# Moving the attention residual from GpSimd to VectorE, transposing router logits by halves inside the shared-expert matmuls, reordering router and shared-expert work on VectorE, and reusing the expert index on TensorE

A Trainium2 kernel in raw Bass, reviewed for correctness before it was run.

## The reference

~~~python
import numpy as np
import jax
import jax.numpy as jnp
def _softmax(x, axis=-1):
    return jax.nn.softmax(x, axis=axis)
def _gelu(x):
    return jax.nn.gelu(x, approximate=True)
def _silu(x):
    return jax.nn.silu(x)
def _sigmoid(x):
    return jax.nn.sigmoid(x)
def _layernorm(x, axis=-1, eps=1e-05):
    m = jnp.mean(x, axis=axis, keepdims=True)
    v = jnp.var(x, axis=axis, keepdims=True)
    return (x - m) / jnp.sqrt(v + eps)
def _scatter_add(tgt, idx, src, axis=0):
    return tgt.at[idx].add(src)
def _segment_sum(src, seg, n):
    return jax.ops.segment_sum(src, seg, n)
kernel_name = 'mk_flamingo_gated_d1_seqx_r8_5054a7'
def setup_inputs(seed: int=0):
    np.random.seed(seed)
    _w = jnp.asarray
    def _rec_inputs():
        import jax
        import jax.numpy as jnp
        _rk = jax.random.key(seed)
        x = 7.22e-05 + 1 * jax.random.normal(jax.random.fold_in(_rk, 1), (8, 128, 512), jnp.float32)
        _lenS = 128 - jax.random.randint(jax.random.fold_in(_rk, 7), (8,), 0, max(1, 128 // 4) + 1, jnp.int32)
        _lenS2 = 128 - jax.random.randint(jax.random.fold_in(_rk, 8), (8,), 0, max(1, 128 // 4) + 1, jnp.int32)
        _ctx_4096P = jax.random.normal(jax.random.fold_in(_rk, 11), (8, 16, 512), jnp.float32)
        _ctx_4096c = jax.random.dirichlet(jax.random.fold_in(_rk, 511), 0.3 * jnp.ones((16,), jnp.float32), (8, 128))
        _ctx_4096t = jnp.einsum('bsk,bkd->bsd', _ctx_4096c, _ctx_4096P)
        _ctx_4096t = _ctx_4096t * jax.lax.rsqrt(jnp.mean(jnp.square(_ctx_4096t)) + 1e-12) * 0.953939
        ctx_4096 = 4.13588e-05 + 0.999923 * (_ctx_4096t + 0.3 * jax.random.normal(jax.random.fold_in(_rk, 611), (8, 128, 512), jnp.float32))
        _validS = jnp.arange(128)[None, :] < _lenS[:, None]
        _validS2 = jnp.arange(128)[None, :] < _lenS2[:, None]
        _causal = jnp.tril(jnp.ones((128, 128), dtype=bool))
        mask_BxSxS2_bk0 = jnp.logical_not(jnp.broadcast_to(_validS2[:, None, :], (8, 128, 128)))
        _g = jax.random.normal(jax.random.fold_in(_rk, 9001), (2, 1), jnp.float32)
        _g = jnp.sign(_g) * jnp.maximum(jnp.abs(_g), 1.0) + (_g == 0) * 1.0
        g_xattn = _g[0]
        g_ffn = _g[1]
        return (x, ctx_4096, mask_BxSxS2_bk0, g_xattn, g_ffn)
    x, ctx_4096, mask_BxSxS2_bk0, g_xattn, g_ffn = _rec_inputs()
    def _L0_xattn_setup():
        import jax, jax.numpy as jnp
        import numpy as np
        B, LQ, LK, D, H, DH = (2, 128, 128, 512, 32, 128)
        EPS = 1e-05
        def _rmsnorm(x, weight):
            var = jnp.mean(jnp.square(x), axis=-1, keepdims=True)
            return x * jax.lax.rsqrt(var + EPS) * weight
        key = jax.random.key(seed)
        ks = jax.random.split(key, 8)
        scale = 0.02
        return {'hidden_states': jax.random.normal(ks[0], (B, LQ, D), jnp.float32), 'key_value_states': jax.random.normal(ks[1], (B, LK, D), jnp.float32), 'attention_mask': jax.random.randint(ks[2], (B, LQ, LK), 0, 2) > 0, 'position_bias': jax.random.normal(ks[3], (H, LQ, LK), jnp.float32), 'ln_weight': jnp.ones((D,), jnp.float32), 'w_q': jax.random.normal(ks[4], (H * DH, D), jnp.float32) * scale, 'w_k': jax.random.normal(ks[5], (H * DH, D), jnp.float32) * scale, 'w_v': jax.random.normal(ks[6], (H * DH, D), jnp.float32) * scale, 'w_out': jax.random.normal(ks[7], (D, H * DH), jnp.float32) * scale}
    _L0_xattn_all = _L0_xattn_setup()
    _L0_xattn_in = {k: v for k, v in _L0_xattn_all.items() if k in ('position_bias', 'ln_weight', 'w_q', 'w_k', 'w_v', 'w_out')}
    del _L0_xattn_all
    def _L0_ffn_setup():
        import jax, jax.numpy as jnp
        import numpy as np
        DIM = 512
        INTER = 128
        E = 16
        GROUPS = 4
        LIM = 2
        K = 2
        SHARED_INTER = 2 * INTER
        SCALE = 1.0
        key = jax.random.key(seed)
        ks = jax.random.split(key, 16)
        def n(k, shape, s=0.02):
            return jax.random.normal(k, shape, jnp.float32) * s
        return {'x': jax.random.normal(ks[0], (1, 256, DIM), jnp.float32), 'router_w': n(ks[1], (DIM, E)), 'router_b': n(ks[2], (E,)), 'router_bias': n(ks[3], (E,), 1.0), 'ew1': n(ks[4], (E, DIM, INTER)), 'eb1': n(ks[5], (E, INTER)), 'ew2': n(ks[6], (E, DIM, INTER)), 'eb2': n(ks[7], (E, INTER)), 'ew3': n(ks[8], (E, INTER, DIM)), 'eb3': n(ks[9], (E, DIM)), 'sw1': n(ks[10], (DIM, SHARED_INTER)), 'sb1': n(ks[11], (SHARED_INTER,)), 'sw2': n(ks[12], (DIM, SHARED_INTER)), 'sb2': n(ks[13], (SHARED_INTER,)), 'sw3': n(ks[14], (SHARED_INTER, DIM)), 'sb3': n(ks[15], (DIM,))}
    _L0_ffn_all = _L0_ffn_setup()
    _L0_ffn_in = {k: v for k, v in _L0_ffn_all.items() if k in ('router_w', 'router_b', 'router_bias', 'ew1', 'eb1', 'ew2', 'eb2', 'ew3', 'eb3', 'sw1', 'sb1', 'sw2', 'sb2', 'sw3', 'sb3')}
    del _L0_ffn_all
    return {'x': x, 'ctx_4096': ctx_4096, 'mask_BxSxS2_bk0': mask_BxSxS2_bk0, 'g_xattn': g_xattn, 'g_ffn': g_ffn, 'L0_xattn_position_bias': _L0_xattn_in['position_bias'], 'L0_xattn_ln_weight': _L0_xattn_in['ln_weight'], 'L0_xattn_w_q': _L0_xattn_in['w_q'], 'L0_xattn_w_k': _L0_xattn_in['w_k'], 'L0_xattn_w_v': _L0_xattn_in['w_v'], 'L0_xattn_w_out': _L0_xattn_in['w_out'], 'L0_ffn_router_w': _L0_ffn_in['router_w'], 'L0_ffn_router_b': _L0_ffn_in['router_b'], 'L0_ffn_router_bias': _L0_ffn_in['router_bias'], 'L0_ffn_ew1': _L0_ffn_in['ew1'], 'L0_ffn_eb1': _L0_ffn_in['eb1'], 'L0_ffn_ew2': _L0_ffn_in['ew2'], 'L0_ffn_eb2': _L0_ffn_in['eb2'], 'L0_ffn_ew3': _L0_ffn_in['ew3'], 'L0_ffn_eb3': _L0_ffn_in['eb3'], 'L0_ffn_sw1': _L0_ffn_in['sw1'], 'L0_ffn_sb1': _L0_ffn_in['sb1'], 'L0_ffn_sw2': _L0_ffn_in['sw2'], 'L0_ffn_sb2': _L0_ffn_in['sb2'], 'L0_ffn_sw3': _L0_ffn_in['sw3'], 'L0_ffn_sb3': _L0_ffn_in['sb3']}
def reference(x, ctx_4096, mask_BxSxS2_bk0, g_xattn, g_ffn, L0_xattn_position_bias, L0_xattn_ln_weight, L0_xattn_w_q, L0_xattn_w_k, L0_xattn_w_v, L0_xattn_w_out, L0_ffn_router_w, L0_ffn_router_b, L0_ffn_router_bias, L0_ffn_ew1, L0_ffn_eb1, L0_ffn_ew2, L0_ffn_eb2, L0_ffn_ew3, L0_ffn_eb3, L0_ffn_sw1, L0_ffn_sb1, L0_ffn_sw2, L0_ffn_sb2, L0_ffn_sw3, L0_ffn_sb3):
    import jax
    import jax.numpy as jnp
    def _L0_xattn_ref(hidden_states, key_value_states, attention_mask, position_bias, ln_weight, w_q, w_k, w_v, w_out):
        import jax, jax.numpy as jnp
        import numpy as np
        B, LQ, LK, D, H, DH = (2, 128, 128, 512, 32, 128)
        EPS = 1e-05
        def _rmsnorm(x, weight):
            var = jnp.mean(jnp.square(x), axis=-1, keepdims=True)
            return x * jax.lax.rsqrt(var + EPS) * weight
        x = _rmsnorm(hidden_states, ln_weight)
        b, lq, _ = x.shape
        lk = key_value_states.shape[1]
        h_q = (x @ w_q.T).reshape(b, lq, H, DH)
        h_k = (key_value_states @ w_k.T).reshape(b, lk, H, DH)
        h_v = (key_value_states @ w_v.T).reshape(b, lk, H, DH)
        score = jnp.einsum('bqhd,bkhd->bhqk', h_q, h_k)
        score = score + position_bias[None]
        m = attention_mask[:, None]
        score = jnp.where(m, score, -jnp.inf)
        score = jax.nn.softmax(score, axis=-1)
        score = jnp.where(m, score, 0.0)
        attn = jnp.einsum('bhqk,bkhd->bqhd', score, h_v).reshape(b, lq, H * DH)
        out = attn @ w_out.T
        return hidden_states + out
    def _L0_ffn_ref(x, router_w, router_b, router_bias, ew1, eb1, ew2, eb2, ew3, eb3, sw1, sb1, sw2, sb2, sw3, sb3):
        import jax, jax.numpy as jnp
        import numpy as np
        DIM = 512
        INTER = 128
        E = 16
        GROUPS = 4
        LIM = 2
        K = 2
        SHARED_INTER = 2 * INTER
        SCALE = 1.0
        shape = x.shape
        xt = x.reshape(-1, DIM)
        T = xt.shape[0]
        logits = xt @ router_w + router_b
        scores = jax.nn.softmax(logits.astype(jnp.float32), axis=-1) + router_bias
        g = scores.reshape(T, GROUPS, E // GROUPS)
        _, gidx = jax.lax.top_k(g.max(axis=-1), LIM)
        keep = jnp.zeros((T, GROUPS), bool).at[jnp.arange(T)[:, None], gidx].set(True)
        masked = jnp.where(keep[:, :, None], g, -jnp.inf).reshape(T, E)
        _, idx = jax.lax.top_k(masked, K)
        vals = (jnp.take_along_axis(scores, idx, axis=1) * SCALE).astype(x.dtype)
        gate = jnp.zeros((T, E), x.dtype).at[jnp.arange(T)[:, None], idx].add(vals)
        def step(y, p):
            w1, b1, w2, b2, w3, b3, ge = p
            h = jax.nn.silu(xt @ w1 + b1) * (xt @ w2 + b2)
            return (y + ge[:, None] * (h @ w3 + b3), None)
        y, _ = jax.lax.scan(step, jnp.zeros_like(xt), (ew1, eb1, ew2, eb2, ew3, eb3, gate.T))
        z = jax.nn.silu(xt @ sw1 + sb1) * (xt @ sw2 + sb2) @ sw3 + sb3
        return (y + z).reshape(shape)
    x = x + jnp.tanh(g_xattn[0]) * _L0_xattn_ref(_layernorm(x, axis=-1), ctx_4096, mask_BxSxS2_bk0, L0_xattn_position_bias, L0_xattn_ln_weight, L0_xattn_w_q, L0_xattn_w_k, L0_xattn_w_v, L0_xattn_w_out)
    x = x + jnp.tanh(g_ffn[0]) * _L0_ffn_ref(_layernorm(x, axis=-1), L0_ffn_router_w, L0_ffn_router_b, L0_ffn_router_bias, L0_ffn_ew1, L0_ffn_eb1, L0_ffn_ew2, L0_ffn_eb2, L0_ffn_ew3, L0_ffn_eb3, L0_ffn_sw1, L0_ffn_sb1, L0_ffn_sw2, L0_ffn_sb2, L0_ffn_sw3, L0_ffn_sb3)
    return x
_drawn_inputs = setup_inputs
def setup_inputs(seed=0):
    import zlib
    import numpy as np
    out = dict(_drawn_inputs(seed))
    spreads = {'L0_xattn_ln_weight': (1.0, 0.537)}
    factors = {'L0_ffn_router_w': 25.632,
     'L0_ffn_router_b': 200.0,
     'L0_ffn_eb1': 37.328,
     'L0_ffn_eb2': 37.029,
     'L0_ffn_sw1': 3.157,
     'L0_ffn_sb1': 8.0,
     'L0_ffn_sw2': 3.073,
     'L0_ffn_sb2': 8.0,
     'L0_ffn_sw3': 3.085,
     'L0_ffn_sb3': 5.416}
    for name, (base, spread) in spreads.items():
        noise = np.random.default_rng([zlib.crc32(name.encode()), seed]).standard_normal(out[name].shape)
        drawn = base * np.exp(spread * noise) if base else spread * noise
        out[name] = jnp.asarray(drawn.astype(out[name].dtype))
    for name, factor in factors.items():
        out[name] = (out[name] * factor).astype(out[name].dtype)
    return out
~~~

## The kernel before

This version passed the check below.

Parts that the change does not touch are left out, as marked.

~~~python
from contextlib import ExitStack
import concourse.bass as bass
from concourse import mybir
F32 = mybir.dt.float32
F32R = mybir.dt.float32r
I32 = mybir.dt.int32
U8 = mybir.dt.uint8
ALU = mybir.AluOpType
ACT = mybir.ActivationFunctionType
AX = mybir.AxisListType
P = 128
B = 8
D = 512
C = D // P
T = B * P
H = 32
G = 4
NG = H // G
HALF = T // 2
BH = B // 2
E = 16
EG = 4
EM = E // EG
SH = 2
TOP = 2
NB = (TOP * T + E * (P - 1)) // P
NS = NB + 1
assert NS == H
POOL_ADDS = 6
GP = 32
W12 = 2 * C * P
EPS = 1e-5
BIG = 1e30
# ... lines 34 to 36 left out
def build(nc, x, ctxT, mask, gains, pbias, lnw, wqk, wv, wo, sw12, sw3, ew12, eb12, ew3, rw, rb, b3, out):
    with ExitStack() as stack:
# ... lines 39 to 139 left out
        cursor = [at_qk]
        def two(name, cols):
            at, cursor[0] = cursor[0], cursor[0] + 2 * cols * 4
            return [place(f"{name}{n}", [P, cols], F32, at + n * cols * 4) for n in range(2)]
# ... lines 144 to 185 left out
        def bank(name):
            return stack.enter_context(nc.psum_tensor(name, [P, D], F32))
# ... lines 188 to 195 left out
        x_slots = nc.dram_tensor("x_slots", (NS * P, D), F32, kind="Internal").ap()
        y_slots = nc.dram_tensor("y_slots", (NS * P, D), F32, kind="Internal").ap()
        x_slot_blocks = x_slots.rearrange("(b p) d -> b p d", p=P)
        y_slot_blocks = y_slots.rearrange("(b p) d -> b p d", p=P)
        def sem(name):
            return stack.enter_context(nc.semaphore(name))
# ... lines 202 to 210 left out
        xb_in = [sem("xb_in0"), sem("xb_in1")]
        bias_b_in = [sem("bias_b_in0"), sem("bias_b_in1")]
        cleared, scattered = sem("cleared"), sem("scattered")
        y_stored = [sem("y_stored0"), sem("y_stored1")]
        y_pick_in = [sem(f"y_pick_in{t}") for t in range(B)]
        ctx_hi_done, ctx_split = sem("ctx_hi_done"), sem("ctx_split")
        wqk_hi_done, wqk_split = sem("wqk_hi_done"), sem("wqk_split")
        wv_hi_done, wv_split = sem("wv_hi_done"), sem("wv_split")
        wo_hi_done, wo_split = sem("wo_hi_done"), sem("wo_split")
        w12_hi_done, w12_split = sem("w12_hi_done"), sem("w12_split")
        w3_hi_done, w3_split = sem("w3_hi_done"), sem("w3_split")
        rw_split = sem("rw_split")
        x_normed, acc_scaled, residual_added, shift_ready, logits_copied, logitsT_psum = map(
            sem, ("x_normed", "acc_scaled", "residual_added", "shift_ready", "logits_copied", "logitsT_psum"))
        ident_done, mask_done, gain_done = sem("ident_done"), sem("mask_done"), sem("gain_done")
        rank_done, rms_ready, ln_ready = map(sem, ("rank_done", "rms_ready", "ln_ready"))
        var_ready, rstd_ready, half_done = sem("var_ready"), sem("rstd_ready"), sem("half_done")
        xn_ready, xT_psum, xT_hi_done, xT_split = map(sem, ("xn_ready", "xT_psum", "xT_hi_done", "xT_split"))
        qk_psum, qk_sbuf, v_psum, v_sbuf = map(sem, ("qk_psum", "qk_sbuf", "v_psum", "v_sbuf"))
        o_psum, o_added = sem("o_psum"), sem("o_added")
        bias_ready, score_psum, score_biased, max_done, exp_done = map(
            sem, ("bias_ready", "score_psum", "score_biased", "max_done", "exp_done"))
        row_scaled = sem("row_scaled")
        probs_ready, pT_psum, pT_sbuf, attn_psum, attn_hi_done, attn_split = map(
            sem, ("probs_ready", "pT_psum", "pT_sbuf", "attn_psum", "attn_hi_done", "attn_split"))
        logits_psum, logits_read, router_in, router_exp, gates_done = map(
# ... lines 237 to 262 left out
        def _(sp):
# ... lines 264 to 266 left out
            for t in range(B):
                sp.dma_start(acc[:, t], x[t]).then_inc(x_in[t], 16)
            sp.dma_start(wqk_raw[:, 0], wqk[0]).then_inc(wqk_in[0], 16)
            def load_step(g, j, first):
# ... lines 271 to 288 left out
            with sp.Fori(1, NG) as g:
                for j in range(G):
                    load_step(g, j, False)
            sp.wait_ge(v_psum, B * NG)
            sp.dma_start(x_res[:], x.rearrange("t p d -> p t d")).then_inc(x_res_in, 16)
            sp.wait_ge(attn_psum, 2 * H)
            for n in range(SH):
                sp.dma_start(w12_raw[n][:], sw12[n]).then_inc(w12_in[n], 16)
                sp.dma_start(w3_raw[n][:], sw3[n]).then_inc(w3_in[n], 16)
            sp.wait_ge(wqk_split, H + 1)
            sp.wait_ge(residual_added, B)
            for n in range(0, E, E // 4):
                sp.dma_start(ew12_s[:, n:n + E // 4], ew12[n:n + E // 4].rearrange("e p c k -> p e c k"))\
                  .then_inc(ew12_in, 16)
            sp.wait_ge(o_psum, B * NG)
            sp.dma_start(b3_raw[:], b3).then_inc(b3_in, 16)
            def load_x(b, k):
                sp.dma_start(xb[k][:], x_slot_blocks[b]).then_inc(xb_in[k], 16)
            def owner_of(b):
                return sp.value_load(owner[0:1, bass.ds(b, 1)], min_val=0, max_val=E - 1)
            def load_bias(e, k):
# ... lines 310 to 313 left out
            def block_step(b, k, pair):
# ... lines 315 to 322 left out
                if not (static and b == 0):
                    store_y(b - 1, 1 - k)
            sp.wait_ge(h_psum, 4 * SH)
            for n in range(0, E, E // 4):
                sp.dma_start(w3_s[:, n:n + E // 4], ew3[n:n + E // 4].rearrange("e p d -> p e d")).then_inc(ew3_in, 16)
# ... lines 328 to 343 left out
        def _(pool):
            nc.gpsimd.memset(ident[:], 0.0).then_inc(ident_done, 1)
            pool.wait_ge(ident_done, 1)
            nc.gpsimd.affine_select(out=ident[:], in_=ident[:], compare_op=ALU.not_equal, fill=1.0,
                                    base=0, pattern=[[-1, P]], channel_multiplier=1).then_inc(ident_done, 1)
            nc.gpsimd.memset(zeros[:], 0.0).then_inc(const_done, 1)
            nc.gpsimd.memset(ones[:], 1.0).then_inc(const_done, 1)
            nc.gpsimd.memset(before[:], 1.0).then_inc(const_done, 1)
            pool.wait_ge(const_done, 3)
            nc.gpsimd.affine_select(out=before[:], in_=before[:], compare_op=ALU.is_gt, fill=0.0,
                                    base=0, pattern=[[1, P]], channel_multiplier=-1).then_inc(const_done, 1)
            nc.gpsimd.memset(minus_half[:], -0.5).then_inc(half_done, 1)
            pool.wait_ge(half_done, 1)
            def to_minus_half(dst, src, count):
                pool.wait_ge(var_ready, count)
                nc.gpsimd.tensor_tensor(dst, src, minus_half[:, 0:src.shape[1]], ALU.pow).then_inc(rstd_ready, 1)
            to_minus_half(rstd[:], rstd[:], 1)
            to_minus_half(rms[:], rms[:], 2)
            def bias_step(g, j, first):
                i = G * g + j
                if first and j == 0:
                    pool.wait_ge(mask_done, 1)
                pool.wait_ge(pos_in[j % 2], 16 * (2 * g + j // 2 + 1))
                need(pool, score_biased, 2 * i)
                nc.gpsimd.tensor_tensor(score_bias[:], mask_bias[:],
                                        pos_bias[:, j % 2].unsqueeze(1).broadcast_to([P, B, P]),
                                        ALU.add).then_inc(bias_ready, 1)
            for j in range(G):
                bias_step(0, j, True)
            with pool.Fori(1, NG) as g:
                for j in range(G):
                    bias_step(g, j, False)
            pool.wait_ge(o_added, B * (NG - 1))
            pool.wait_ge(gain_done, 1)
            pool.wait_ge(x_res_in, 16)
            for t in range(B):
                nc.gpsimd.tensor_scalar(acc[:, t], acc[:, t], gain[:, 0:1], None, ALU.mult).then_inc(acc_scaled, 1)
                pool.wait_ge(acc_scaled, t + 1)
                nc.gpsimd.tensor_tensor(acc[:, t], acc[:, t], x_res[:, t], ALU.add).then_inc(residual_added, 1)
            for t in range(B):
                to_minus_half(rstd[:, t:t + 1], rstd[:, t:t + 1], 3 + t)
                pool.wait_ge(rstd_ready, 3 + t)
                nc.gpsimd.tensor_tensor(shift[:, t:t + 1], neg_mean[:, t:t + 1], rstd[:, t:t + 1],
                                        ALU.mult).then_inc(shift_ready, 1)
            pool.wait_ge(o_psum, B * NG)
            nc.gpsimd.iota(rank_i[:], pattern=[[0, B], [-1, E]], base=E, channel_multiplier=0).then_inc(rank_done, 1)
            nc.gpsimd.iota(block_no_i[:], pattern=[[1, NS]], base=0, channel_multiplier=0).then_inc(rank_done, 1)
            nc.gpsimd.memset(gates[:, 0:1, :], 1.0).then_inc(rank_done, 1)
            nc.gpsimd.memset(gates3[:], 0.0).then_inc(rank_done, 1)
            nc.gpsimd.iota(round_up_i[:], pattern=[[-1, 2]], base=1, channel_multiplier=0).then_inc(rank_done, 1)
            for n in range(2):
                nc.gpsimd.memset(scan[n][:, 0:E // 2], 0.0).then_inc(rank_done, 1)
            nc.gpsimd.memset(cum[:, 0, :], 0.0).then_inc(rank_done, 1)
            for padded in (masks_before, sums[0], sums[1]):
                nc.gpsimd.memset(padded[:, 0:B], 0.0).then_inc(rank_done, 1)
            pool.wait_ge(xn_ready, 2 * B)
            pool.wait_ge(cleared, 2 * 16 * NS)
            for n in range(TOP):
                pool.wait_ge(slots_ready, n + 1)
                for t in range(B):
                    nc.gpsimd.indirect_dma_start(
                        out=x_slots, out_offset=bass.IndirectOffsetOnAxis(ap=slot_i[n][:, t:t + 1], axis=0),
                        in_=x2n[:, t], in_offset=None, bounds_check=NB * P - 1, oob_is_err=False).then_inc(scattered, 16)
            pool.wait_ge(shared_added, B)
            pool.wait_ge(gate_raw_ready, 1)
            pool.wait_ge(stores_known, 1)
            stores = [pool.value_load(stores_i[0:1, k:k + 1], min_val=P, max_val=16 * NB) for k in range(2)]
            for k in range(2):
                pool.wait_ge(y_stored[k], stores[k])
            nc.gpsimd.tensor_tensor(gate_f[:].rearrange("p n t -> p (n t)"), gate_raw[:].rearrange("p n t -> p (n t)"),
                                    gain[:, 1:2].broadcast_to([P, TOP * B]), ALU.mult).then_inc(gate_ready, 1)
            def pick_up(t):
                for n in range(TOP):
                    nc.gpsimd.indirect_dma_start(
                        out=y_pick[:, n, t], out_offset=None, in_=y_slots,
                        in_offset=bass.IndirectOffsetOnAxis(ap=slot_i[n][:, t:t + 1], axis=0),
                        bounds_check=NB * P - 1, oob_is_err=False).then_inc(y_pick_in[t], 16)
            def add_first(t):
                pool.wait_ge(y_pick_in[t], 16 * TOP)
                nc.gpsimd.tensor_scalar(y_pick[:, 0, t], y_pick[:, 0, t], gate_f[:, 0, t:t + 1], None,
                                        ALU.mult).then_inc(y_scaled, 1)
                pool.wait_ge(y_scaled, t + 1)
                nc.gpsimd.tensor_tensor(acc[:, t], acc[:, t], y_pick[:, 0, t], ALU.add).then_inc(first_added, 1)
            pool.wait_ge(gate_ready, 1)
            for t in range(B):
                pick_up(t)
# ... lines 430 to 432 left out
        def _(pe):
            def three(psum, pairs, closed=True):
                n = len(pairs)
                for k, (l_hi, l_lo, r_hi, r_lo) in enumerate(pairs):
# ... lines 437 to 439 left out
                return last
            def cols(t, w=P):
                return slice(t * w, (t + 1) * w)
            def turn_tokens(src, t):
                for c in range(C):
                    last = nc.tensor.transpose(ps_turn[t % 2][:, cols(c)], src[:, t, cols(c)], ident[:])
                last.then_inc(xT_psum, 1)
            def project_qk(g, j, which, half):
                hi, lo = (xT_hi, xT_lo) if which == 0 else (ctx_hi, ctx_lo)
                tok = cols(half, HALF)
                three(ps_job[half][:], [(wqk_hi[:, j % 2, which, c], wqk_lo[:, j % 2, which, c],
                                         hi[:, c, tok], lo[:, c, tok]) for c in range(C)]).then_inc(qk_psum, 1)
            def project_v(t):
                three(ps_job[t % 2][:], [(ctx_hi[:, c, cols(t)], ctx_lo[:, c, cols(t)], wv_hi[:, c], wv_lo[:, c])
# ... lines 454 to 480 left out
            def head_step(g, j, first):
# ... lines 482 to 506 left out
                if first and j == 0:
                    turn_when_free(4)
                    turn_when_free(5)
                    pe.wait_ge(xT_split, BH)
                pe.wait_ge(qk_sbuf, 4 * i + 1)
                project_qk(g, j, 0, 0)
# ... lines 513 to 576 left out
            score(H - 1)
            pe.wait_ge(wo_split, NG)
            pe.wait_ge(attn_split, 2 * (H - 1))
            out_ahead(0)
            out_ahead(1)
            turn_probs(H - 1)
            out_ahead(2)
            attend(H - 1, G - 1)
            out_ahead(3)
            for t in range(4):
                pe.wait_ge(attn_split, 2 * H)
                out_part(t, [G - 1])
            for t in range(4, B):
                pe.wait_ge(o_added, B * (NG - 1) + t - 3)
                out_part(t, range(G))
                if t == 4:
                    turn_x2(0)
                turn_x2(t - 3)
            def shared_h(n, which, half):
                tok = cols(half, HALF)
                psum = (ps_h1, ps_h2)[which][half]
                if n:
                    pe.wait_ge((silu_done, h_gated)[which], half + 1)
                three(psum[:], [(w12_hi[n][:, which, c], w12_lo[n][:, which, c],
                                 xT_hi[:, c, tok], xT_lo[:, c, tok]) for c in range(C)]).then_inc(h_psum, 1)
            turn_x2(5)
            pe.wait_ge(w12_split, 1)
            pe.wait_ge(xT_split, B + 4)
            pe.wait_ge(o_added, B * (NG - 1) + 6)
            shared_h(0, 0, 0)
            turn_x2(6)
            shared_h(0, 1, 0)
            turn_x2(7)
            pe.wait_ge(rw_split, 1)
            pe.wait_ge(o_added, B * NG)
            for half in range(2):
                pe.wait_ge(xT_split, B + BH * (half + 1))
                tok = cols(half, HALF)
                three(ps_score[half][0:E, :], [(rw_hi[:, c], rw_lo[:, c], xT_hi[:, c, tok], xT_lo[:, c, tok])
                                               for c in range(C)]).then_inc(logitsT_psum, 1)
            shared_h(0, 0, 1)
            pe.wait_ge(logits_copied, 2)
            for t in range(B):
                last = nc.tensor.transpose(ps_score[0][:, cols(t, E)], logitsT[:, cols(t)], ident[0:E, 0:E])
            last.then_inc(logits_psum, 1)
            shared_h(0, 1, 1)
            pe.wait_ge(w12_split, 2)
            shared_h(1, 0, 0)
            shared_h(1, 1, 0)
            shared_h(1, 0, 1)
            shared_h(1, 1, 1)
            pe.wait_ge(const_done, 4)
            pe.wait_ge(counts_ready, 1)
            masks = rt[10]
            nc.tensor.matmul(ps_score[1][:, 0:B * E], before[:], masks[:].rearrange("p t e -> p (t e)"),
                             start=True, stop=False)
            nc.tensor.matmul(ps_score[1][:, 0:B * E], ones[:], cum[:, 0:B].rearrange("p t e -> p (t e)"),
# ... lines 634 to 665 left out
            def turn_h(b, k):
                pe.wait_ge(hb_gated, b + 1)
                need(pe, hbT_sbuf, b - 1)
                nc.tensor.transpose(ps_score[k][:, 0:P], h_gate_b[k][:], ident[:]).then_inc(hbT_psum, 1)
            def owner_of(b):
                return pe.value_load(owner[0:1, bass.ds(b, 1)], min_val=0, max_val=E - 1)
            def block_y(b, k, e):
                pe.wait_ge(hbT_sbuf, b + 1)
                need(pe, yb_sbuf, b - 1)
                nc.tensor.matmul(ps_job[k][:], hT_b[k][:], w3_s[:, e], start=True, stop=True).then_inc(yb_psum, 1)
            def block_step(b, k, pair):
                static = isinstance(b, int)
                later = not (static and b == 0)
                e = owner_of(b)
                if later:
                    e_before = owner_of(b - 1)
                pe.wait_ge(xbT_sbuf, b + 1)
                need(pe, hb_biased, b - 1)
                for c in range(C):
                    last = nc.tensor.matmul(ps_attn[k][:, 0:2 * P], xbT[k][:, cols(c)], ew12_s[:, e, c],
                                            start=(c == 0), stop=(c == C - 1))
                    if c == 1 and later:
                        turn_h(b - 1, 1 - k)
                last.then_inc(hb_psum, 1)
                if not (static and b + 2 >= NB):
                    turn_x(b + 2, k, pair + 2 + (1 - k))
                if later:
                    block_y(b - 1, 1 - k, e_before)
            pe.wait_ge(owner_ready, 1)
            pe.wait_ge(ew12_in, 16 * 4)
            pe.wait_ge(ew3_in, 16 * 4)
            turn_x(0, 0, 1)
            turn_x(1, 1, 1)
            pe.wait_ge(shared_added, B)
            pair_loop(pe, block_step)
            turn_h(NB - 1, 0)
            block_y(NB - 1, 0, owner_of(NB - 1))
        @block.scalar
        def _(act):
            act.dma_start(gain[:], gains.partition_broadcast(P)).then_inc(gain_in, 16)
            act.dma_start(lnw_s[:], lnw.partition_broadcast(P)).then_inc(lnw_in, 16)
            act.dma_start(mask_u8[:], mask.rearrange("b q k -> q b k")).then_inc(mask_in, 16)
            def copy(dst, src):
                return nc.scalar.activation(dst, src, ACT.Copy)
            def tokens_hi(t, n):
                act.wait_ge(xT_psum, n + 1)
                copy(xT_hi[:, :, t * P:(t + 1) * P],
                     ps_turn[t % 2][:].rearrange("p (c k) -> p c k", c=C)).then_inc(xT_hi_done, 1)
            def exps(i, half):
                act.wait_ge(max_done, 2 * i + 1 + half)
# ... lines 716 to 726 left out
            def take_pT(i):
                for half in range(2):
                    act.wait_ge(pT_psum, 2 * i + 1 + half)
                    copy(pT[:, half], ps_turn[half][:]).then_inc(pT_sbuf, 1)
            def take_attn_hi(i, slot):
                for half in range(2):
# ... lines 733 to 736 left out
            act.wait_ge(gain_in, 16)
            nc.scalar.activation(gain[:], gain[:], ACT.Tanh).then_inc(gain_done, 1)
            for c in range(C):
                act.wait_ge(ctx_in[c], 32)
                copy(ctx_hi[:, c], ctx_raw[:, c]).then_inc(ctx_hi_done, 1)
            act.wait_ge(rms_ready, 1)
            for t in range(B):
                scaled(xn[:, t], acc[:, t], rms_scale[:, t:t + 1], rms_shift[:, t:t + 1]).then_inc(x_normed, 1)
            def head_step(g, j, first):
                i = G * g + j
# ... lines 747 to 774 left out
            for j in range(G):
                head_step(0, j, True)
                if j == 0:
                    for t in range(B):
                        scaled(acc[:, t], acc[:, t], rstd[:, t:t + 1], shift[:, t:t + 1]).then_inc(ln_ready, 1)
            with act.Fori(1, NG) as g:
                for j in range(G):
# ... lines 782 to 786 left out
            def split_w12(n):
                act.wait_ge(w12_in[n], 16)
                copy(w12_hi[n][:].rearrange("p w c k -> p (w c k)"), w12_raw[n][:, 0:W12]).then_inc(w12_hi_done, 1)
            def split_w3(n):
                act.wait_ge(w3_in[n], 16)
                copy(w3_hi[n][:], w3_raw[n][:]).then_inc(w3_hi_done, 1)
            def normalise_x2(t):
                act.wait_ge(shift_ready, t + 1)
                scaled(x2n[:, t], acc[:, t], rstd[:, t:t + 1], shift[:, t:t + 1]).then_inc(xn_ready, 1)
            for t in range(B):
# ... lines 797 to 839 left out
        def _(dve):
            V = nc.vector
# ... lines 842 to 869 left out
            chain(last)
            V.tensor_scalar(rstd[:], mean_var[:, :, 1], EPS, None, ALU.add).then_inc(var_ready, 1)
            dve.wait_ge(rstd_ready, 1)
            V.scalar_tensor_tensor(out=shift[:], in0=mean_var[:, :, 0], scalar=-1.0, in1=rstd[:],
                                   op0=ALU.mult, op1=ALU.mult)
            chain(V.tensor_tensor(rms[:], mean_var[:, :, 1], rstd[:], ALU.mult))
            chain(V.tensor_tensor(rms[:], rms[:], rstd[:], ALU.mult))
            V.tensor_scalar(rms[:], rms[:], EPS, None, ALU.add).then_inc(var_ready, 1)
            dve.wait_ge(rstd_ready, 2)
            V.tensor_tensor(rms_shift[:], shift[:], rms[:], ALU.mult)
            V.tensor_tensor(rms_scale[:], rstd[:], rms[:], ALU.mult).then_inc(rms_ready, 1)
            split(wqk_hi[:, 0], wqk_lo[:, 0], wqk_raw[:, 0], wqk_in[0], 16, wqk_hi_done, wqk_split, 1)
            dve.wait_ge(lnw_in, 16)
            for t in range(B):
                dve.wait_ge(x_normed, t + 1)
                V.tensor_tensor(xn[:, t], xn[:, t], lnw_s[:], ALU.mult).then_inc(xn_ready, 1)
            dve.wait_ge(mask_in, 16)
            V.tensor_scalar(mask_bias[:], mask_u8[:], -1.0, BIG, ALU.add, ALU.mult).then_inc(mask_done, 1)
            dve.wait_ge(mask_done, 1)
            chain(V.tensor_reduce(any_mask[:], mask_bias[:], AX.X, ALU.max))
# ... lines 890 to 895 left out
            def bias_and_max(i):
                dve.wait_ge(bias_ready, i + 1)
                for half in range(2):
                    dve.wait_ge(score_psum, 2 * i + 1 + half)
                    V.tensor_tensor(probs[:, half], ps_score[half][:].rearrange("p (b k) -> p b k", b=BH),
                                    score_bias[:, BH * half:BH * (half + 1)], ALU.add).then_inc(score_biased, 1)
                for half in range(2):
                    dve.wait_ge(score_biased, 2 * i + 1 + half)
                    V.tensor_reduce(neg_max[:, half], probs[:, half], AX.X, ALU.max, negate=True).then_inc(max_done, 1)
            def normalise(i, count):
                for half in range(2):
# ... lines 907 to 909 left out
                    V.tensor_tensor(row_scale[:, half], row_inv[:, half], any_mask[:, BH * half:BH * (half + 1)],
                                    ALU.mult).then_inc(count, 1)
                    dve.wait_ge(count, 4 * i + 2 * half + 2)
                    V.tensor_tensor(probs[:, half], probs[:, half],
                                    row_scale[:, half].unsqueeze(2).broadcast_to([P, BH, P]),
                                    ALU.mult).then_inc(probs_ready, 1)
            def take_attn_lo(i, slot):
                for half in range(2):
# ... lines 918 to 924 left out
            def head_step(g, j, first):
# ... lines 926 to 931 left out
                if j == 1 and not first:
                    for t in range(B):
                        add_out(g - 1, t).then_inc(o_added, 1)
                n = (j + 1) % 2
                if before:
                    normalise(i - 1, row_scaled)
                split(wqk_hi[:, n], wqk_lo[:, n], wqk_raw[:, n], wqk_in[n], 16 * (2 * g + (j + 1) // 2 + 1),
                      wqk_hi_done, wqk_split, i + 2)
                if j == 3:
                    split(wo_hi[:], wo_lo[:], wo_raw[:], wo_in, 16 * (g + 1), wo_hi_done, wo_split, g + 1)
                if before:
                    take_attn_lo(i - 1, (j - 1) % G)
            for j in range(G):
                head_step(0, j, True)
            dve.wait_ge(ln_ready, B)
            with dve.Fori(1, NG) as g:
                for j in range(G):
                    head_step(g, j, False)
            bias_and_max(H - 1)
            normalise(H - 1, row_scaled)
            take_attn_lo(H - 1, G - 1)
            def w12_lo_part(buf, count):
                dve.wait_ge(w12_hi_done, count)
                V.tensor_tensor(w12_lo[buf][:].rearrange("p w c k -> p (w c k)"), w12_raw[buf][:, 0:W12],
                                w12_hi[buf][:].rearrange("p w c k -> p (w c k)"), ALU.subtract).then_inc(w12_split, 1)
            def w3_lo_part(buf, count):
                dve.wait_ge(w3_hi_done, count)
                V.tensor_tensor(w3_lo[buf][:], w3_raw[buf][:], w3_hi[buf][:], ALU.subtract).then_inc(w3_split, 1)
            for t in range(B):
                dve.wait_ge(o_psum, B * (NG - 1) + t + 1)
                dve.wait_ge(residual_added, t + 1)
                V.scalar_tensor_tensor(out=acc[:, t], in0=ps_out[t % 4][:], scalar=gain[:, 0:1], in1=acc[:, t],
                                       op0=ALU.mult, op1=ALU.add).then_inc(o_added, 1)
                dve.wait_ge(o_added, B * (NG - 1) + t + 1)
                chain(V.bn_stats(stats[:, t], acc[:, t]))
                chain(V.bn_aggr(mean_var[:, t], stats[:, t]))
                V.tensor_scalar(neg_mean[:, t:t + 1], mean_var[:, t, 0:1], -1.0, None, ALU.mult)
                V.tensor_scalar(rstd[:, t:t + 1], mean_var[:, t, 1:2], EPS, None, ALU.add).then_inc(var_ready, 1)
                if t >= 3:
                    tokens_lo(t - 3, B + t - 3)
# ... lines 972 to 975 left out
            for n in range(SH):
                w3_lo_part(n, n + 1)
            def gate_h(n, half):
                dve.wait_ge(h_psum, 4 * n + 2 * half + 2)
                dve.wait_ge(silu_done, 2 * n + half + 1)
                V.scalar_tensor_tensor(out=hT[:, half], in0=ps_h2[half][:], scalar=w12_raw[n][:, W12 + 1:W12 + 2],
                                       in1=silu[:, half], op0=ALU.add, op1=ALU.mult).then_inc(h_gated, 1)
            def h_lo(n, half):
                dve.wait_ge(h_hi_done, 2 * n + half + 1)
                tok = slice(half * HALF, (half + 1) * HALF)
                V.tensor_tensor(hT_lo[n][:, tok], hT[:, half], hT_hi[n][:, tok], ALU.subtract).then_inc(h_split, 1)
            def along(a, n):
                return a.unsqueeze(2).broadcast_to([P, B, n])
# ... lines 989 to 994 left out
                return tiles[2]
            def pick_two(src, less, rank, tiles, ones, n):
                one = pick_first(src, rank, tiles[0:3], ones[0:2], n)
                chain(V.scalar_tensor_tensor(out=less[:], in0=one[:], scalar=-BIG, in1=src[:],
                                             op0=ALU.mult, op1=ALU.add))
                two = pick_first(less, rank, tiles[3:6], ones[2:4], n)
                return one, two
            dve.wait_ge(b3_in, 16)
            V.tensor_copy(b3_s[:], b3_raw[:]).then_inc(b3_hi_done, 1)
            dve.wait_ge(b3_hi_done, 1)
            V.tensor_tensor(b3_s[2 * GP:], b3_raw[2 * GP:], b3_s[2 * GP:], ALU.subtract).then_inc(b3_split, 2)
            logits, shifted = rt[0], rt[1]
            dve.wait_ge(logits_psum, 1)
            dve.wait_ge(rb_in, 16)
            V.tensor_tensor(logits[:], ps_score[0][:, 0:B * E].rearrange("p (t e) -> p t e", t=B),
                            rb_s[:, 0].unsqueeze(1).broadcast_to([P, B, E]), ALU.add).then_inc(logits_read, 1)
            dve.wait_ge(logits_read, 1)
            chain(V.tensor_reduce(r1[0][:], logits[:], AX.X, ALU.max))
            V.tensor_tensor(shifted[:], logits[:], along(r1[0][:], E), ALU.subtract).then_inc(router_in, 1)
            gate_h(0, 0)
            h_lo(0, 0)
            dve.wait_ge(rank_done, 11)
            rank = rt[2]
            V.tensor_copy(block_no[:], block_no_i[:])
            V.tensor_copy(round_up[:], round_up_i[:])
            chain(V.tensor_copy(rank[:], rank_i[:]))
            dve.wait_ge(router_exp, 1)
            chain(V.tensor_reduce(r1[1][:], shifted[:], AX.X, ALU.add))
            chain(V.reciprocal(r1[2][:], r1[1][:]))
            chain(V.tensor_tensor(shifted[:], shifted[:], along(r1[2][:], E), ALU.mult))
            scores = rt[0]
            chain(V.tensor_tensor(scores[:], shifted[:], rb_s[:, 1].unsqueeze(1).broadcast_to([P, B, E]), ALU.add))
            gate_h(0, 1)
            chain(V.tensor_reduce(rg[0][:], scores[:].rearrange("p t (g m) -> p t g m", g=EG), AX.X, ALU.max))
            one, two = pick_two(rg[0], rg[1], rank[:, :, 0:EG], rg[2:8], r1[3:7], EG)
            chain(V.tensor_tensor(rg[8][:], one[:], two[:], ALU.add))
            chain(V.tensor_scalar(rg[9][:], rg[8][:], -1.0, BIG, ALU.add, ALU.mult))
            kept = rt[1]
            chain(V.tensor_tensor(kept[:].rearrange("p t (g m) -> p (t g) m", g=EG),
                                  scores[:].rearrange("p t (g m) -> p (t g) m", g=EG),
                                  rg[9][:].rearrange("p t g -> p (t g)").unsqueeze(2).broadcast_to([P, B * EG, EM]),
                                  ALU.add))
            picked = pick_two(kept, rt[9], rank[:], rt[3:9], r1[3:7], E)
            masks = rt[10]
            V.tensor_tensor(masks_before[:, B:], picked[0][:], picked[1][:], ALU.add)
            chain(V.tensor_tensor(masks[:], picked[0][:], picked[1][:], ALU.add))
            chain(V.tensor_tensor(sums[0][:, B:], masks[:], masks_before[:, B - 1:2 * B - 1], ALU.add))
            chain(V.tensor_tensor(sums[1][:, B:], sums[0][:, B:], sums[0][:, B - 2:2 * B - 2], ALU.add))
# ... lines 1043 to 1058 left out
                chain(V.tensor_tensor(dst[:, E // 2:], src[:, E // 2:], src[:, E // 2 - d:E // 2 + E - d], ALU.add))
                src, dst = dst, src
            end = src[:, E // 2:]
            chain(V.tensor_tensor(first_slot[:], end, nblocks[:], ALU.subtract))
            slots = rt[2]
            chain(V.scalar_tensor_tensor(
                out=slots[:], in0=first_slot[:].unsqueeze(1).broadcast_to([P, B, E]), scalar=float(P),
                in1=ps_score[1][:, 0:B * E].rearrange("p (t e) -> p t e", t=B), op0=ALU.mult, op1=ALU.add))
            for n in range(TOP):
                chain(V.tensor_tensor(rt[9][:], picked[n][:], slots[:], ALU.mult))
                chain(V.tensor_reduce(slot_f[n][:], rt[9][:], AX.X, ALU.add))
                V.tensor_copy(slot_i[n][:], slot_f[n][:]).then_inc(slots_ready, 1)
            gate_h(1, 0)
            h_lo(0, 1)
            h_lo(1, 0)
            chain(V.tensor_tensor(ended[:], block_no[:].unsqueeze(2).broadcast_to([1, NS, E]),
                                  end[0:1].unsqueeze(1).broadcast_to([1, NS, E]), ALU.is_ge))
            chain(V.tensor_reduce(owner_f[:], ended[:], AX.X, ALU.add))
            V.tensor_scalar(owner[:], owner_f[:], float(E - 1), None, ALU.min).then_inc(owner_ready, 1)
            gate_h(1, 1)
            h_lo(1, 1)
            chain(V.tensor_tensor(stores_i[:], round_up[:], end[0:1, E - 1:E].broadcast_to([1, 2]), ALU.add))
            chain(V.tensor_scalar(stores_i[:], stores_i[:], 1, None, ALU.arith_shift_right))
            V.tensor_scalar(stores_i[:], stores_i[:], 4, None, ALU.logical_shift_left).then_inc(stores_known, 1)
            for n in range(TOP):
                chain(V.tensor_tensor(rt[9][:], picked[n][:], scores[:], ALU.mult))
# ... lines 1085 to 1088 left out
            for t in range(B):
                dve.wait_ge(shared_psum, t + 1)
                V.scalar_tensor_tensor(out=acc[:, t], in0=ps_job[t % 2][:], scalar=gain[:, 1:2], in1=acc[:, t],
                                       op0=ALU.mult, op1=ALU.add).then_inc(shared_added, 1)
            def take_hT(b, k):
                dve.wait_ge(hbT_psum, b + 1)
                V.tensor_copy(hT_b[k][:], ps_score[k][:, 0:P]).then_inc(hbT_sbuf, 1)
            def block_step(b, k, pair):
                if not (isinstance(b, int) and b == 0):
# ... lines 1098 to 1101 left out
                dve.wait_ge(silu_b_done, b + 1)
                V.tensor_tensor(h_gate_b[k][:], silu_b[k][:], h_b[k][:, P:2 * P], ALU.mult).then_inc(hb_gated, 1)
            pair_loop(dve, block_step)
            take_hT(NB - 1, 0)
            dve.wait_ge(gate_ready, 1)
            for t in range(B):
# ... lines 1108 to 1113 left out
                V.scalar_tensor_tensor(out=y_pick[:, 1, t], in0=y_pick[:, 1, t], scalar=gate_f[:, 1, t:t + 1],
                                       in1=acc[:, t], op0=ALU.mult, op1=ALU.add).then_inc(final_ready, 1)
def kernel(x, ctx_4096, mask_BxSxS2_bk0, g_xattn, g_ffn, L0_xattn_position_bias, L0_xattn_ln_weight,
           L0_xattn_w_q, L0_xattn_w_k, L0_xattn_w_v, L0_xattn_w_out, L0_ffn_router_w, L0_ffn_router_b,
# ... lines 1118 to 1121 left out
    from concourse.bass_utils import run_bass_kernel_spmd as run
    def chunks(wT, width):
        return wT.reshape(C, P, -1, width).transpose(2, 1, 0, 3)
    wq = chunks(np.asarray(L0_xattn_w_q).T, P)
# ... lines 1126 to 1159 left out
    for name in arrays:
        a = arrays[name] = np.ascontiguousarray(arrays[name])
        args.append(nc.dram_tensor(f"{name}_dram", a.shape, mybir.dt.from_np(a.dtype), kind="ExternalInput").ap())
    out = nc.dram_tensor("out_dram", (B, P, D), F32, kind="ExternalOutput").ap()
# ... lines 1164 to 1167 left out
~~~

## The change

The change shortens the path from the last attention head to the router and then to the expert blocks. The scale-and-add of the residual becomes one fused VectorE instruction per token tile, placed in time that VectorE would spend waiting for the last softmax. The router logits are transposed half by half into a free PSUM bank, with a piece of the shared-expert matmul between the halves, and VectorE runs the router before most of the shared-expert gating. TensorE keeps a block's expert number from one step to the next instead of loading it twice, except in the `k = 1` steps inside the loop, which load it again.

~~~diff
--- before.py
+++ after.py
@@ -219,10 +219,10 @@
         wo_hi_done, wo_split = sem("wo_hi_done"), sem("wo_split")
         w12_hi_done, w12_split = sem("w12_hi_done"), sem("w12_split")
         w3_hi_done, w3_split = sem("w3_hi_done"), sem("w3_split")
         rw_split = sem("rw_split")
-        x_normed, acc_scaled, residual_added, shift_ready, logits_copied, logitsT_psum = map(
-            sem, ("x_normed", "acc_scaled", "residual_added", "shift_ready", "logits_copied", "logitsT_psum"))
+        x_normed, residual_added, shift_ready, logits_copied, logitsT_psum = map(
+            sem, ("x_normed", "residual_added", "shift_ready", "logits_copied", "logitsT_psum"))
         ident_done, mask_done, gain_done = sem("ident_done"), sem("mask_done"), sem("gain_done")
         rank_done, rms_ready, ln_ready = map(sem, ("rank_done", "rms_ready", "ln_ready"))
         var_ready, rstd_ready, half_done = sem("var_ready"), sem("rstd_ready"), sem("half_done")
         xn_ready, xT_psum, xT_hi_done, xT_split = map(sem, ("xn_ready", "xT_psum", "xT_hi_done", "xT_split"))
@@ -372,15 +372,8 @@
                 bias_step(0, j, True)
             with pool.Fori(1, NG) as g:
                 for j in range(G):
                     bias_step(g, j, False)
-            pool.wait_ge(o_added, B * (NG - 1))
-            pool.wait_ge(gain_done, 1)
-            pool.wait_ge(x_res_in, 16)
-            for t in range(B):
-                nc.gpsimd.tensor_scalar(acc[:, t], acc[:, t], gain[:, 0:1], None, ALU.mult).then_inc(acc_scaled, 1)
-                pool.wait_ge(acc_scaled, t + 1)
-                nc.gpsimd.tensor_tensor(acc[:, t], acc[:, t], x_res[:, t], ALU.add).then_inc(residual_added, 1)
             for t in range(B):
                 to_minus_half(rstd[:, t:t + 1], rstd[:, t:t + 1], 3 + t)
                 pool.wait_ge(rstd_ready, 3 + t)
                 nc.gpsimd.tensor_tensor(shift[:, t:t + 1], neg_mean[:, t:t + 1], rstd[:, t:t + 1],
@@ -591,15 +584,20 @@
                 out_part(t, range(G))
                 if t == 4:
                     turn_x2(0)
                 turn_x2(t - 3)
-            def shared_h(n, which, half):
+            def shared_h(n, which, half, chunks=range(C)):
                 tok = cols(half, HALF)
                 psum = (ps_h1, ps_h2)[which][half]
                 if n:
                     pe.wait_ge((silu_done, h_gated)[which], half + 1)
-                three(psum[:], [(w12_hi[n][:, which, c], w12_lo[n][:, which, c],
-                                 xT_hi[:, c, tok], xT_lo[:, c, tok]) for c in range(C)]).then_inc(h_psum, 1)
+                for c in chunks:
+                    w_hi, w_lo = w12_hi[n][:, which, c], w12_lo[n][:, which, c]
+                    nc.tensor.matmul(psum[:], w_lo, xT_hi[:, c, tok], start=(c == 0), stop=False)
+                    nc.tensor.matmul(psum[:], w_hi, xT_lo[:, c, tok], start=False, stop=False)
+                    last = nc.tensor.matmul(psum[:], w_hi, xT_hi[:, c, tok], start=False, stop=(c == C - 1))
+                if C - 1 in chunks:
+                    last.then_inc(h_psum, 1)
             turn_x2(5)
             pe.wait_ge(w12_split, 1)
             pe.wait_ge(xT_split, B + 4)
             pe.wait_ge(o_added, B * (NG - 1) + 6)
@@ -613,13 +611,17 @@
                 pe.wait_ge(xT_split, B + BH * (half + 1))
                 tok = cols(half, HALF)
                 three(ps_score[half][0:E, :], [(rw_hi[:, c], rw_lo[:, c], xT_hi[:, c, tok], xT_lo[:, c, tok])
                                                for c in range(C)]).then_inc(logitsT_psum, 1)
-            shared_h(0, 0, 1)
-            pe.wait_ge(logits_copied, 2)
-            for t in range(B):
-                last = nc.tensor.transpose(ps_score[0][:, cols(t, E)], logitsT[:, cols(t)], ident[0:E, 0:E])
-            last.then_inc(logits_psum, 1)
+            def turn_logits(half):
+                pe.wait_ge(logits_copied, half + 1)
+                for t in range(BH * half, BH * (half + 1)):
+                    last = nc.tensor.transpose(ps_turn[0][:, cols(t, E)], logitsT[:, cols(t)], ident[0:E, 0:E])
+                last.then_inc(logits_psum, 1)
+            turn_logits(0)
+            shared_h(0, 0, 1, range(0, 1))
+            turn_logits(1)
+            shared_h(0, 0, 1, range(1, C))
             shared_h(0, 1, 1)
             pe.wait_ge(w12_split, 2)
             shared_h(1, 0, 0)
             shared_h(1, 1, 0)
@@ -676,18 +678,18 @@
             def block_step(b, k, pair):
                 static = isinstance(b, int)
                 later = not (static and b == 0)
                 e = owner_of(b)
-                if later:
-                    e_before = owner_of(b - 1)
                 pe.wait_ge(xbT_sbuf, b + 1)
                 need(pe, hb_biased, b - 1)
                 for c in range(C):
                     last = nc.tensor.matmul(ps_attn[k][:, 0:2 * P], xbT[k][:, cols(c)], ew12_s[:, e, c],
                                             start=(c == 0), stop=(c == C - 1))
                     if c == 1 and later:
                         turn_h(b - 1, 1 - k)
                 last.then_inc(hb_psum, 1)
+                e_before = owner_of(b - 1) if not static and k == 1 else held[0]
+                held[0] = e
                 if not (static and b + 2 >= NB):
                     turn_x(b + 2, k, pair + 2 + (1 - k))
                 if later:
                     block_y(b - 1, 1 - k, e_before)
@@ -696,11 +698,12 @@
             pe.wait_ge(ew3_in, 16 * 4)
             turn_x(0, 0, 1)
             turn_x(1, 1, 1)
             pe.wait_ge(shared_added, B)
+            held = [None]
             pair_loop(pe, block_step)
             turn_h(NB - 1, 0)
-            block_y(NB - 1, 0, owner_of(NB - 1))
+            block_y(NB - 1, 0, held[0])
         @block.scalar
         def _(act):
             act.dma_start(gain[:], gains.partition_broadcast(P)).then_inc(gain_in, 16)
             act.dma_start(lnw_s[:], lnw.partition_broadcast(P)).then_inc(lnw_in, 16)
@@ -946,10 +949,20 @@
             dve.wait_ge(ln_ready, B)
             with dve.Fori(1, NG) as g:
                 for j in range(G):
                     head_step(g, j, False)
+            def add_residual(t):
+                V.scalar_tensor_tensor(out=acc[:, t], in0=acc[:, t], scalar=gain[:, 0:1], in1=x_res[:, t],
+                                       op0=ALU.mult, op1=ALU.add).then_inc(residual_added, 1)
             bias_and_max(H - 1)
+            dve.wait_ge(gain_done, 1)
+            dve.wait_ge(x_res_in, 16)
+            dve.wait_ge(o_added, B * (NG - 1))
+            for t in range(2):
+                add_residual(t)
             normalise(H - 1, row_scaled)
+            for t in range(2, B):
+                add_residual(t)
             take_attn_lo(H - 1, G - 1)
             def w12_lo_part(buf, count):
                 dve.wait_ge(w12_hi_done, count)
                 V.tensor_tensor(w12_lo[buf][:].rearrange("p w c k -> p (w c k)"), w12_raw[buf][:, 0:W12],
@@ -1003,17 +1016,15 @@
             V.tensor_copy(b3_s[:], b3_raw[:]).then_inc(b3_hi_done, 1)
             dve.wait_ge(b3_hi_done, 1)
             V.tensor_tensor(b3_s[2 * GP:], b3_raw[2 * GP:], b3_s[2 * GP:], ALU.subtract).then_inc(b3_split, 2)
             logits, shifted = rt[0], rt[1]
-            dve.wait_ge(logits_psum, 1)
+            dve.wait_ge(logits_psum, 2)
             dve.wait_ge(rb_in, 16)
-            V.tensor_tensor(logits[:], ps_score[0][:, 0:B * E].rearrange("p (t e) -> p t e", t=B),
+            V.tensor_tensor(logits[:], ps_turn[0][:, 0:B * E].rearrange("p (t e) -> p t e", t=B),
                             rb_s[:, 0].unsqueeze(1).broadcast_to([P, B, E]), ALU.add).then_inc(logits_read, 1)
             dve.wait_ge(logits_read, 1)
             chain(V.tensor_reduce(r1[0][:], logits[:], AX.X, ALU.max))
             V.tensor_tensor(shifted[:], logits[:], along(r1[0][:], E), ALU.subtract).then_inc(router_in, 1)
-            gate_h(0, 0)
-            h_lo(0, 0)
             dve.wait_ge(rank_done, 11)
             rank = rt[2]
             V.tensor_copy(block_no[:], block_no_i[:])
             V.tensor_copy(round_up[:], round_up_i[:])
@@ -1023,11 +1034,12 @@
             chain(V.reciprocal(r1[2][:], r1[1][:]))
             chain(V.tensor_tensor(shifted[:], shifted[:], along(r1[2][:], E), ALU.mult))
             scores = rt[0]
             chain(V.tensor_tensor(scores[:], shifted[:], rb_s[:, 1].unsqueeze(1).broadcast_to([P, B, E]), ALU.add))
-            gate_h(0, 1)
+            gate_h(0, 0)
             chain(V.tensor_reduce(rg[0][:], scores[:].rearrange("p t (g m) -> p t g m", g=EG), AX.X, ALU.max))
             one, two = pick_two(rg[0], rg[1], rank[:, :, 0:EG], rg[2:8], r1[3:7], EG)
+            gate_h(0, 1)
             chain(V.tensor_tensor(rg[8][:], one[:], two[:], ALU.add))
             chain(V.tensor_scalar(rg[9][:], rg[8][:], -1.0, BIG, ALU.add, ALU.mult))
             kept = rt[1]
             chain(V.tensor_tensor(kept[:].rearrange("p t (g m) -> p (t g) m", g=EG),
@@ -1067,8 +1079,9 @@
             for n in range(TOP):
                 chain(V.tensor_tensor(rt[9][:], picked[n][:], slots[:], ALU.mult))
                 chain(V.tensor_reduce(slot_f[n][:], rt[9][:], AX.X, ALU.add))
                 V.tensor_copy(slot_i[n][:], slot_f[n][:]).then_inc(slots_ready, 1)
+            h_lo(0, 0)
             gate_h(1, 0)
             h_lo(0, 1)
             h_lo(1, 0)
             chain(V.tensor_tensor(ended[:], block_no[:].unsqueeze(2).broadcast_to([1, NS, E]),
~~~

## The check

The check is the build for the chip, then a run in the instruction-level simulator with its race detector on. The run must end, and the outputs must be finite and agree with the reference within bounds. The ways it can end:

A. it passes
B. a data race: two accesses to the same memory (SBUF, PSUM or DRAM) that nothing orders, a PSUM bank conflict among them
C. a semaphore race: a wait that different increments can meet, or an increment or clear that is not ordered with a wait and can change what the wait sees
D. deadlock or hang: instructions wait on each other for ever, whether the build finds the cycle, the simulator stops, or the run times out
E. NaN or inf turns up in an output or on the way
F. wrong values: finite, but they differ from the reference by more than the check allows
G. a read of memory that was never written or still holds another tile's data, or an access out of bounds
H. the build refuses the kernel: no space, an operand or instruction that the hardware rules do not allow, or a check of the builder such as low-precision accumulation
I. the chip stops the program with an error

## The review, before the run

**Residual on VectorE.** `add_residual` reads `acc`, `gain` and `x_res`.
- Each input has a direct wait: `o_added` at 56, `gain_done` at 1, `x_res_in` at 16.
- The 56 comes from VectorE's own seven trips of `add_out`, so it cannot block.
- `x_res_in` needs SP past `v_psum` = 64. No `project_v` follows `score(H - 1)` on TensorE, and `bias_and_max(H - 1)` already needs that score. The loop on VectorE also consumes the last `wqk` load. No cycle found.
- `residual_added` still reaches 8, as SP's wait before `ew12_s` and the per-tile VectorE waits require.

**Waits dropped from GpSimd.**
- It still reads `gain[:, 1:2]` for `gate_f`, but after `shared_added` = 8. VectorE issues those increments after its own `gain_done` wait, so the order is transitive.
- Its writes of `rstd` and `shift` follow `var_ready` 3+t, which come after all eight residual adds.

**Logits in `ps_turn[0]`.**
- Its last user was `turn_x2(6)`. TensorE passes `xT_split` ≥ 16 before the second logits matmul, so both evacuations are done.
- VectorE reads at `logits_psum` ≥ 2, matching two increments. The expert `turn_x` into the turn banks follows `owner_ready`, which is after that read.
- `logits_copied` ≥ 1 for half 0 is sound if one engine copies both halves in order, as ScalarE appears to do.
- Splitting `shared_h(0, 0, 1)` keeps `start` at c = 0, `stop` at c = 3 and one `h_psum` increment. The transposes between the pieces go to another bank, by the aliasing that the waits imply: `ps_out` over job and score, h over job and attn.

**Gating order on VectorE.**
- The increments keep their order: `h_gated` (0,0), (0,1), (1,0), (1,1), and `h_split` likewise.
- The second-chunk matmuls wait for `h_gated` 1 and 2, both raised before `counts_ready`, so TensorE gets through.
- A new dependency appears: `gate_h(0, 0)` now follows the `router_exp` wait. ScalarE, whose code is not shown, must run the router exp before its first copy of `hT` to `hT_hi`. The opposite order was legal before and would now hang. `router_in` was already raised before `h_gated`, so exp first is the likely order.
- Similarly, ScalarE must copy both logits halves before the silu that needs `h_psum` 3. Again this is the natural order.

**`hT` reuse (least trust).** `h_lo(0, 0)` reads `hT[:, 0]`, and `gate_h(1, 0)` now overwrites it as the next VectorE instruction.
- ScalarE's read is covered by `h_hi_done` ≥ 1.
- VectorE's own read is ordered only by the engine's in-order execution. `h_psum` 6 and `silu_done` 3 do not depend on `h_split`. Before, many `chain` waits lay between the two.
- This is a write after a read on one in-order engine. The VectorE skill page warns of a read after a write there, so this case should hold.

**Expert index.** `turn_x(b + 2, k, pair + 2 + (1 - k))` must wait for load b//2 + 2. That gives pair p the blocks 2p+1 (k = 1) and 2p+2 (k = 0).
- k = 1 is therefore traced first in a trip and reloads `owner_of(b - 1)`. k = 0 then uses the value loaded in the same trip, so the odd-looking condition is right.
- Block 0 does not use `held`.
- Static block 27 uses the register last loaded for block 26 inside the loop. That needs the register to survive the loop's end. Blocks 28 to 30 and the tail use the static loads.
- If that register were reused, block 26 is probably empty padding with owner 15, so the result would likely not change.

**Numerics.** The fused residual is the same fp32 expression. The `shared_h` products are the same hi/lo terms, and the router arithmetic is unchanged.

Chances: A 69%, B 11%, C 2%, D 10%, E 1%, F 3%, G 1%, H 3%, I 0%.

Forecast: A.

## The result

The version failed with a data race.

~~~text
RaceCondition: Single-core race (core 0)
WRITE(hT_119) without proper synchronization with prior op READ(hT_119) which is DVE instruction #719, but this WRITE is only synchronized with DVE instructions through #717.
Prior Instruction I-4291 : DVE TensorTensor wait:S[h_hi_done]>=1 out=[dt.float32r@hT_lo0_116_set:[[1024, 128], [1, 512]]] in=[dt.float32@hT_119_set:[[1024, 128], [1, 512]], dt.float32r@hT_hi0_114_set:[[1024, 128], [1, 512]]] op=AluOpType.subtract  update:S[h_split]++1
Current Instruction I-4294 : DVE TensorScalarPtr wait:S[silu_done]>=3 out=[dt.float32@hT_119_set:[[1024, 128], [1, 512]]] in=[dt.float32@ps_job1_set:[[512, 128], [1, 512]], dt.float32@w12_raw1_110_set+1025:[[1026, 128], [1, 1]], dt.float32@silu_118_set:[[1024, 128], [1, 512]]] op0=AluOpType.add reverse0=False op1=AluOpType.mult reverse1=False apply_transpose=False is_tensor_scalar_addr=False is_scalar_tensor_tensor=True is_tensor_tensor_scan=False negate_second_output=False  update:S[h_gated]++1
Prior Instruction Traceback:
  File
~~~

## The repair

A later version passed the same check. Against the failing version:

~~~diff
--- before.py
+++ after.py
@@ -984,18 +984,19 @@
                     tokens_lo(t - 3, B + t - 3)
                 if t in (3, 5):
                     w12_lo_part(t // 4, t // 4 + 1)
             for t in range(B - 3, B):
                 tokens_lo(t, B + t)
             for n in range(SH):
                 w3_lo_part(n, n + 1)
             def gate_h(n, half):
                 dve.wait_ge(h_psum, 4 * n + 2 * half + 2)
+                need(dve, h_split, 2 * (n - 1) + half + 1 if n else 0)
                 dve.wait_ge(silu_done, 2 * n + half + 1)
                 V.scalar_tensor_tensor(out=hT[:, half], in0=ps_h2[half][:], scalar=w12_raw[n][:, W12 + 1:W12 + 2],
                                        in1=silu[:, half], op0=ALU.add, op1=ALU.mult).then_inc(h_gated, 1)
             def h_lo(n, half):
                 dve.wait_ge(h_hi_done, 2 * n + half + 1)
                 tok = slice(half * HALF, (half + 1) * HALF)
                 V.tensor_tensor(hT_lo[n][:, tok], hT[:, half], hT_hi[n][:, tok], ALU.subtract).then_inc(h_split, 1)
             def along(a, n):
                 return a.unsqueeze(2).broadcast_to([P, B, n])
@@ -1075,20 +1076,20 @@
             slots = rt[2]
             chain(V.scalar_tensor_tensor(
                 out=slots[:], in0=first_slot[:].unsqueeze(1).broadcast_to([P, B, E]), scalar=float(P),
                 in1=ps_score[1][:, 0:B * E].rearrange("p (t e) -> p t e", t=B), op0=ALU.mult, op1=ALU.add))
             for n in range(TOP):
                 chain(V.tensor_tensor(rt[9][:], picked[n][:], slots[:], ALU.mult))
                 chain(V.tensor_reduce(slot_f[n][:], rt[9][:], AX.X, ALU.add))
                 V.tensor_copy(slot_i[n][:], slot_f[n][:]).then_inc(slots_ready, 1)
             h_lo(0, 0)
+            h_lo(0, 1)
             gate_h(1, 0)
-            h_lo(0, 1)
             h_lo(1, 0)
             chain(V.tensor_tensor(ended[:], block_no[:].unsqueeze(2).broadcast_to([1, NS, E]),
                                   end[0:1].unsqueeze(1).broadcast_to([1, NS, E]), ALU.is_ge))
             chain(V.tensor_reduce(owner_f[:], ended[:], AX.X, ALU.add))
             V.tensor_scalar(owner[:], owner_f[:], float(E - 1), None, ALU.min).then_inc(owner_ready, 1)
             gate_h(1, 1)
             h_lo(1, 1)
             chain(V.tensor_tensor(stores_i[:], round_up[:], end[0:1, E - 1:E].broadcast_to([1, 2]), ALU.add))
             chain(V.tensor_scalar(stores_i[:], stores_i[:], 1, None, ALU.arith_shift_right))
~~~

## Which parts matter

Each of these was run through the same check:

- only the part of the repair at lines 993 to 993 (from `dve.wait_ge(silu_done, 2 * n + half + 1)`) of the failing version: passed the check
- only the part of the repair at lines 1084 to 1085 (from `gate_h(1, 0)`) of the failing version: failed with a data race, as before

## Why

The write is `gate_h(1, 0)`. Its instruction waits for `silu_done` at 3 (2·1 + 0 + 1), reads `w12_raw1`, and writes `hT`. The earlier read is `h_lo(0, 0)`: it waits for `h_hi_done` at 1, writes `hT_lo0`, and reads `hT`. Both access patterns in the message start at the same place and run over 512 columns, so both touch `hT[:, 0]`.

Before the change, `h_lo(0, 0)` stood directly after `gate_h(0, 0)`, ahead of most of the router. Dozens of `chain(...)` calls lay between it and `gate_h(1, 0)`. The change moved it to the line in front of `gate_h(1, 0)`:

`h_lo(0, 0)`
`gate_h(1, 0)`

No wait on VectorE's own progress remains between them. The waits inside `gate_h(1, 0)` do not supply one:

- `h_psum` at 6 is raised by `shared_h(1, 1, 0)`. TensorE had waited for `silu_done` at 1 in `shared_h(1, 0, 0)` and for `h_gated` at 1 in this call. That reaches back only to `gate_h(0, 0)`.
- `silu_done` at 3 comes from ScalarE, whose code for this step is left out. The tool shows that it carries nothing past #717 either.

The numbers fit a simple count of Vector operations. `h_lo(0, 0)` is #719. In front of it stands `V.tensor_copy(slot_i[n][:], slot_f[n][:])`, which is not chained, as #718. The chained `tensor_reduce` before that is #717, the last instruction that VectorE had waited for. The body of `chain` is left out, so this count is a reading.

The added line that cures it is `need(dve, h_split, 2 * (n - 1) + half + 1 if n else 0)`. For `gate_h(1, 0)` the count is 1 and for `gate_h(1, 1)` it is 2. Only `h_lo` is seen to raise `h_split`. In the failing order it does so as (0,0), (0,1), (1,0), (1,1). Count 1 therefore means that `h_lo(0, 0)` has completed, and count 2 that `h_lo(0, 1)` has. Both precede their waiters on the same engine, so the wait cannot hang. It is a real ordering, because the increment belongs to the reading instruction. The run with this line alone passed.

For `gate_h(1, 1)` the new wait adds little. Two `chain(...)` calls, on `ended` and `owner_f`, already lay between it and `h_lo(0, 1)`.

Moving `h_lo(0, 1)` ahead of `gate_h(1, 0)` does not remove the race. It puts one more Vector instruction between the read and the write, with its wait for `h_hi_done` at 2, but no wait for `h_lo(0, 0)` itself. The run with this part alone failed with a data race as before. It may give VectorE something to do before the new wait; no run above measures that.

The rest of the change has no part in the failure. The residual on VectorE, the logits in `ps_turn[0]`, the split `shared_h` and the held expert index all stand unaltered in the version that passed with the one line.

## On a chip

The evidence does not settle this. The Trainium skill's page "VectorE: DVE Perf Modes" says that the gap between Vector instructions is no data-visibility fence, and it measures stale data for a read after a write, but it gives no case of a write after a read between two instructions. Both instructions walk the same 512 fp32 columns in order and the second writes only behind its own pipeline, so harm looks unlikely; that is an inference from the code, not run.

## The review in hindsight

The review named the right buffer, the right pair of instructions and the right missing link. It wrote: "`h_psum` 6 and `silu_done` 3 do not depend on `h_split`. Before, many `chain` waits lay between the two." It even called this the place of least trust.

The step that went wrong came next: "This is a write after a read on one in-order engine. The VectorE skill page warns of a read after a write there, so this case should hold." It took program order on one engine as an ordering that the check accepts, and took a page's silence on one hazard as permission. B received 11%, against 69% for A.

Three things in hand spoke against that step. The check runs a race detector, so the question was whether any wait orders the two accesses, and the review had just found none. The same page says that the gap after a Vector instruction is not a data-visibility fence. The move of `h_lo(0, 0)` in the diff also took away the `chain` waits that had stood between the pair in the passing version.

Its other doubts did not come true: the version with only the added wait passed, so the residual, the logits bank and the expert index were sound for this check, and the feared hang over `router_exp` did not occur.

## What to carry to other kernels

When instructions are reordered on one engine, list for each moved reader the next writer of the same buffer, and ask which wait now stands between them. Waits put there for other data may have been the only ordering. The race detector does not take program order on VectorE as ordering for a write after a read, and in these runs an extra instruction in between did not help, while a wait for the count that the reader's own increment brings did.
